# A change to a kernel

A Trainium2 kernel in raw Bass. Each change is traced through the code before it is run; then its result is given, and at the end why.

## The inputs

The reference program's inputs, by name, type and shape:

~~~text
L0_attn_hidden_states: float32 [8, 512, 128]
L0_attn_Wq: float32 [128, 128]
L0_attn_Wk: float32 [128, 128]
L0_attn_Wv: float32 [128, 128]
L0_attn_Wlr: float32 [32, 128]
L0_attn_Wg: float32 [128, 128]
L0_attn_Wo: float32 [128, 128]
L0_attn_cq: float32 [128, 4]
L0_attn_ck: float32 [128, 4]
L0_attn_cv: float32 [128, 4]
L0_attn_W_in_init: float32 [1, 4, 16, 8]
L0_attn_W_out_init: float32 [1, 4, 16, 8]
L0_attn_ln_g: float32 [8]
L0_attn_ln_b: float32 [8]
L0_ffn_W_router: float32 [8, 128]
L0_ffn_W_gate: float32 [8, 512, 128]
L0_ffn_W_up: float32 [8, 512, 128]
L0_ffn_W_down: float32 [8, 128, 512]
L1_attn_in_proj_w: float32 [128, 512]
L1_attn_conv_w: float32 [256, 1, 4]
L1_attn_conv_b: float32 [256]
L1_attn_x_proj_w: float32 [256, 96]
L1_attn_dt_proj_w: float32 [64, 256]
L1_attn_dt_proj_b: float32 [256]
L1_attn_A_log: float32 [256, 16]
L1_attn_D_param: float32 [256]
L1_attn_out_proj_w: float32 [256, 128]
L1_ffn_gate_w: float32 [128, 8]
L1_ffn_gate_b: float32 [8]
L1_ffn_w1: float32 [8, 128, 512]
L1_ffn_b1: float32 [8, 512]
L1_ffn_w2: float32 [8, 512, 128]
L1_ffn_b2: float32 [8, 128]
~~~

## The kernel

This version passes the check below. Parts that the changes do not touch are left out, as marked.

~~~python
from contextlib import ExitStack
import concourse.bass as bass
from concourse import mybir
F32 = mybir.dt.float32
BF16 = mybir.dt.bfloat16
I32 = mybir.dt.int32
U32 = mybir.dt.uint32
ALU = mybir.AluOpType
ACT = mybir.ActivationFunctionType
AX_X = mybir.AxisListType.X
P = 128
B, L, D = 8, 512, 128
T = B * L
NT = T // P
G4 = NT // 4
H, HD, DI, CH = 16, 8, 4, 16
NCH = L // CH
E = 8
F = 512
FC = F // P
CONV = 4
TILES_A = 2 * T // P + E
CAP = int(1.25 * T / E)
CT = CAP // P
DIN, NS, DTR = 256, 16, 64
XD = DTR + 2 * NS
GD = DIN // P
TPS = 3
# ... lines 29 to 34 stand in the diff
    a = ap.unsqueeze(axis)
    shape = list(a.shape)
    shape[axis] = n
    return a.broadcast_to(shape)
def flat(a):
    return a if len(a.shape) == 2 else a.rearrange("p a b -> p (a b)") if len(a.shape) == 3 else a.rearrange("p a b c -> p (a b c)")
class Region:
    def __init__(self, tile):
        self.cols, self.at = flat(tile), 0
    def take(self, *shape):
        n = 1
        for s in shape:
            n *= s
        a = self.cols[:, self.at:self.at + n]
        self.at += n
        assert self.at <= self.cols.shape[1]
        if len(shape) == 2:
            a = a.rearrange("p (a b) -> p a b", a=shape[0])
        if len(shape) == 3:
            a = a.rearrange("p (a b c) -> p a b c", a=shape[0], b=shape[1])
        return a
class Order:
    def __init__(self, eng, sem):
        self.eng, self.sem, self.base, self.n = eng, sem, 0, 0
    def mark(self, ins):
        self.n += 1
        ins.then_inc(self.sem, 1)
        return self.n
    def wait(self, n=None):
        n = self.n if n is None else n
        v = self.base + n
        self.eng.wait_ge(self.sem, v)
    def link(self, ins):
        self.mark(ins)
        self.wait()
# ... lines 70 to 76 left out
def build(nc, d):
    with ExitStack() as ctx:
        def sb(name, shape, dt=F32):
            return ctx.enter_context(nc.sbuf_tensor(name, shape, dt))
        def sem(name):
            return ctx.enter_context(nc.semaphore(name))
        def dram(name, shape):
# ... lines 84 to 90 stand in the diff
        slots_y1 = dram("slots_y1", [E * CAP, D])
        bc_scr = dram("bc_scr", [2 * 2 * NS, L])
        ps = ctx.enter_context(nc.psum_tensor("ps", [P, 8, 512], F32))
        ident = sb("ident", [P, P])
        upper = sb("upper", [P, P])
        ones = sb("ones", [P, P])
# ... lines 97 to 100 left out
        xn = sb("xn", [P, NT, D])
        xnT = sb("xnT", [P, T])
        stats = sb("stats", [P, NT, 6])
        mv = sb("mv", [P, NT, 2])
        rstd = sb("rstd", [P, NT])
        wproj = sb("wproj", [P, 4 * P])
        wlr = sb("wlr", [P, 2 * H])
        wo = sb("wo", [P, D])
        taps = sb("taps", [P, 3, CONV])
        ln_gb = sb("ln_gb", [P, 2])
        wrt = sb("wrt", [P, E])
        wg_a = sb("wg_a", [P, E * F])
        wu_a = sb("wu_a", [P, E * F])
        wd_a = sb("wd_a", [P, E * FC * D])
        cv = sb("cv", [P, 4, L])
        gateT = sb("gateT", [P, T])
        K = sb("K", [P, HD, L])
        V = sb("V", [P, HD, L])
        Q = sb("Q", [P, HD, L])
        O = sb("O", [P, HD, L])
        nrm = sb("nrm", [P, 2, L])
# ... lines 122 to 132 left out
        tl = sb("tl", [P, 3, E])
# ... lines 134 to 145 stand in the diff
        r = Region(xn[:])
        th, hid = r.take(TPS, F), r.take(TPS, F)
# ... lines 148 to 155 left out
        EK, EQ = r.take(DI, CH), r.take(DI, CH)
        VV = r.take(2, HD * CH)
# ... lines 158 to 163 stand in the diff
        WI, WO = sb("WI", [P, 2, DI * HD]), sb("WO", [P, 2, DI * HD])
        MK, MQ, ZK, ZQ = (sb(n, [P, CH]) for n in ("MK", "MQ", "ZK", "ZQ"))
# ... lines 166 to 171 left out
        a_neg, w_rt1, b_rt1, b_e1, b_e2 = r.take(GD, NS), r.take(E), r.take(E), r.take(E, FC), r.take(E)
# ... lines 173 to 201 left out
        x_loaded = sem("x_loaded")
# ... lines 203 to 209 left out
        ln_var = sem("ln_var")
        ln_std = sem("ln_std")
        xn_ready = sem("xn_ready")
        xnT_ps = sem("xnT_ps")
        xnT_copied = sem("xnT_copied")
# ... lines 215 to 231 left out
        logits_ps = sem("logits_ps")
        logits_ready = sem("logits_ready")
        probs_ready = sem("probs_ready")
        mask_ready = sem("mask_ready")
        ranks_ps = sem("ranks_ps")
        slots_ready = sem("slots_ready")
# ... lines 238 to 241 left out
        rec_k = sem("rec_k")
# ... lines 243 to 252 left out
        o_ps = sem("o_ps")
        o_copied = sem("o_copied")
# ... lines 255 to 261 left out
        hidT_copied = sem("hidT_copied")
# ... lines 263 to 275 stand in the diff
        y_gathered = sem("y_gathered")
        mix_ready = sem("mix_ready")
        mix_silu = sem("mix_silu")
        x1_ready = sem("x1_ready")
        out_stored = sem("out_stored")
        w1_loaded = sem("w1_loaded")
# ... lines 282 to 322 left out
        N_W1 = 13
# ... lines 324 to 367 left out
        def _(sp):
# ... lines 369 to 403 left out
            for k in range(TPS):
                sp.wait_ge(xg_used, k + 1)
                sp.dma_start(xg[:, k, :], slots_x[(TPS + k) * P:(TPS + k + 1) * P, :]).then_inc(xg_loaded[k], 16)
            with sp.Fori(1, ROUTED_STEPS - 1) as c:
                for k in range(TPS):
                    sp.wait_ge(xg_used, c * TPS + (k + 1))
                    sp.dma_start(xg[:, k, :], slots_x[bass.ds((c + 1) * (TPS * P) + k * P, P), :]).then_inc(xg_loaded[k], 16)
                    sp.wait_ge(y_copied, c * TPS + (k + 2 - TPS))
                    sp.dma_start(slots_y[bass.ds((c - 1) * (TPS * P) + k * P, P), :], yg[:, k, :]).then_inc(y_stored[k], 16)
# ... lines 413 to 428 stand in the diff
                             (flat(a_neg), "a_log"), (w_rt1, "w_rt1"), (b_rt1, "b_rt1"), (flat(b_e1), "b_e1"),
# ... lines 430 to 435 stand in the diff
                sp.dma_start(xg1[k], slots_x1[bass.ds(e * CAP, CAP), :].rearrange("(i p) c -> p i c", p=P)).then_inc(e1_loaded[k], 16)
# ... lines 437 to 442 left out
            def b_load(c, q):
# ... lines 444 to 447 left out
                at = NS * (c % 2) + q
                sp.dma_start(b_rows[:, 2 * (q % 2):2 * (q % 2) + 2, :].rearrange("p n t -> p (n t)"),
                             pair[at:at + 1, :].partition_broadcast(P).rearrange("p o t -> p (o t)")).then_inc(b_loaded[q % 2], 16)
            def c_load(c, q):
# ... lines 452 to 456 left out
                at = NS // 2 * (c % 2) + NS // 4 + q
# ... lines 458 to 496 left out
        def _(pool):
# ... lines 498 to 532 left out
            def q_product(c):
                pool.wait_ge(p3_ready, c)
                pool.wait_ge(q_ps, c)
                pq_of(pool, c).then_inc(pq_ready, 1)
            def o_product(c):
                pool.wait_ge(qh_ready, c + 1)
                pool.wait_ge(o_ps, c + 1)
                op_of(pool).then_inc(op_ready, 1)
            q_product(FIRST)
            with pool.Fori(FIRST, AFTER - 1) as c:
# ... lines 543 to 563 stand in the diff
            for i in range(NT):
                for j in range(2):
# ... lines 566 to 616 left out
                                                ).then_inc(y1_gathered[g], 16)
# ... lines 618 to 643 stand in the diff
                pe.wait_ge(xnT_copied, b + 1)
# ... lines 645 to 649 left out
                if b >= 1:
                    pe.wait_ge(gate_copied, b)
# ... lines 652 to 658 stand in the diff
                pe.wait_ge(xg_loaded[k], c * 16 - (FIRST - 1) * 16)
                since(pe, y_copied, c * TPS - FIRST * TPS + (k - 2))
                pe.transpose(ps[:, 0, 0:P], xg[:, k, :], ident[:]).then_inc(xg_used, 1)
# ... lines 662 to 694 left out
            def step(c, here, before=False, after=False):
                if here:
                    xg_T(c, 2)
                if before:
                    hid_T(c - 1, 2)
                q_sums(c, 0, 4)
                if before:
                    down(c - 1, 2)
                if here:
                    up(c, 2)
                q_sums(c, 4, HD)
                for k in range(2):
                    if after:
                        xg_T(c + 1, k)
                    if here:
                        hid_T(c, k)
                        down(c, k)
                    if after:
                        up(c + 1, k)
                    if k == 0:
                        o_sums(c)
            with pe.Fori(0, FIRST - 1) as c:
                step(c, False)
            step(FIRST - 1, False, after=True)
            step(FIRST, True, after=True)
# ... lines 720 to 741 stand in the diff
                if p == 0:
                    pe.wait_ge(e1_loaded[k], 48 * (e // 2 + 1))
                since(pe, moe_out, q)
                bank = ps[:, 7, :]
# ... lines 746 to 748 left out
                elif p < 10:
                    f, half = divmod(p - 2, 2)
                    m = pe.matmul(bank[:, 0:CAP // 2], w_e1[k][:, f * P:(f + 1) * P],
                                  xgT1[:, half * (CAP // 2):(half + 1) * (CAP // 2)], start=True, stop=True)
                elif p < 12:
                    half = p - 10
# ... lines 755 to 761 left out
            def inner(r, g):
                bank = ps[:, in_bank(r, g), :]
# ... lines 764 to 848 left out
            inner(0, 1)
# ... lines 850 to 855 stand in the diff
            delta(0, 0)
# ... lines 857 to 866 left out
        def _(act):
# ... lines 868 to 881 left out
            for cu in range(NCU):
# ... lines 883 to 889 left out
                if w == 2:
                    act.wait_ge(gate_ps, b + 1)
                    act.activation(gateT[:, b * L:(b + 1) * L], ps[:, 6, :], ACT.Copy).then_inc(gate_copied, 1)
                    act.wait_ge(lr_ps, b + 1)
                    if b >= 2:
                        act.wait_ge(lr_stored[b % 2], 16 * (b // 2))
# ... lines 896 to 902 stand in the diff
                if n == 1:
                    act.wait_ge(norm2, 1)
                act.activation(TMP, t[:], ACT.Square).then_inc(squared, 1)
            for n in range(2):
                act.wait_ge(norm2, n + 1)
                act.activation(nrm[:, n, :], nrm[:, n, :], ACT.Sqrt).then_inc(norm_root, 1)
# ... lines 909 to 920 left out
            def hT(c, k):
                act.wait_ge(hidT_ps, c * TPS - (FIRST * TPS - k - 1))
                act.activation(hidT[:, k, :], ps[:, 1 + 2 * k, :], ACT.Copy).then_inc(hidT_copied, 1)
            def y(c, k):
                act.wait_ge(y_ps, c * TPS - (FIRST * TPS - k - 1))
                act.wait_ge(y_stored[k], c * 16 - (FIRST - 1) * 16)
                act.activation(yg[:, k, :], ps[:, 0, 0:D], ACT.Copy).then_inc(y_copied, 1)
            def o_copy(c):
                act.wait_ge(o_ps, c + 2)
# ... lines 930 to 936 stand in the diff
                if start:
                    exp(E3[:, DI:2 * DI, :], rec_3, exp_3, temper)
                else:
                    exp(E3, rec_3, exp_3, temper)
                exp(EK, rec_k, exp_k)
                if not start:
                    o_copy(c - 1)
                if before:
                    y(c - 1, 1)
                if here:
                    xT(c, 2)
                if before:
                    hT(c - 1, 2)
                if not last:
                    act.activation(VC, packed(V, c, 1), ACT.Copy).then_inc(v_packed, 1)
                    act.activation(KK, packed(K, c, 2), ACT.Copy).then_inc(k_packed, 1)
                if before:
                    y(c - 1, 2)
                if here:
                    act.preload_act_table(ACT.Silu)
# ... lines 957 to 962 stand in the diff
                    xT(c + 1, 0)
                exp(EQ, rec_q, exp_q)
                if here:
                    hT(c, 0)
                if not last:
                    act.activation(VV.rearrange("p j (e l) -> p e j l", e=HD),
                                   V[:, :, bass.ds(c * CH, 2 * CH)].rearrange("p e (j l) -> p e j l", j=2), ACT.Copy).then_inc(v_pair, 1)
                if here:
                    y(c, 0)
                if after:
# ... lines 973 to 978 stand in the diff
            step(FIRST - 1, False, after=True)
            step(FIRST, True, after=True)
# ... lines 981 to 1011 stand in the diff
                bank = ps[:, 7, :]
# ... lines 1013 to 1015 left out
                elif p < 10:
                    f, half = divmod(p - 2, 2)
                    i = act.activation(hid1[:, f, half * (CAP // 2):(half + 1) * (CAP // 2)], bank[:, 0:CAP // 2], ACT.Relu,
                                       bias=b_e1[:, e, f:f + 1])
                elif p < 12:
                    half = p - 10
                    i = act.activation(yT1[:, half * (CAP // 2):(half + 1) * (CAP // 2)], bank[:, 0:CAP // 2], ACT.Identity,
                                       bias=b_e2[:, e:e + 1])
# ... lines 1024 to 1115 left out
            def scale(g):
# ... lines 1117 to 1124 left out
            for k, g in enumerate(LAST_ORDER):
                if k + 2 < G4:
                    scale(LAST_ORDER[k + 2])
                act.wait_ge(mix_ready, G4 + k + 1)
                v = flat(y1_first)[:, g * 512:(g + 1) * 512]
                act.activation(v, v, ACT.Silu).then_inc(mix_silu, 1)
        @block.vector
# ... lines 1132 to 1138 stand in the diff
                for i in range(NT):
# ... lines 1140 to 1151 stand in the diff
                else:
                    o.link(tt(lg, lgf, bc(b_rt1, 1, NT), ALU.add))
                o.link(dve.tensor_reduce(lmx[:], lg, AX_X, ALU.max))
                tt(lg, lg, bc(lmx[:], 2, E), ALU.subtract).then_inc(logits_ready, 1)
                dve.wait_ge(probs_ready, layer + 1)
# ... lines 1157 to 1169 left out
                for j in range(2):
                    o.mark(tt(w12[:, j, :], top[:, :, j], wsum[:], ALU.mult))
                    o.mark(tt(oh[:, j], bc(iota_e[:], 1, NT), bc(e12[:, j, :], 2, E), ALU.is_equal))
# ... lines 1173 to 1183 stand in the diff
                    o.link(dve.tensor_copy(tl_i[:], tl[:, 0, :]))
# ... lines 1185 to 1206 left out
                o.wait()
# ... lines 1208 to 1211 left out
                o.link(dve.tensor_scalar(kept[:], kept[:], -float(SKIP), float(SKIP), ALU.mult, ALU.add))
# ... lines 1213 to 1219 stand in the diff
                w, s = cu % 3, cu % 4
# ... lines 1221 to 1258 left out
            o.wait()
            o.mark(tt(PP[:, 0:DI], rows(K[:, :, 0:CH]), fast(WI[:, 1, :]), ALU.mult))
            o.wait()
            o.link(red(SK, PP[:, 0:DI], AX_X, ALU.add))
            o.mark(red(MK[:], over_D(SK), AX_X, ALU.max))
            o.mark(red(M3[:, DI:2 * DI], SK, AX_X, ALU.max))
# ... lines 1265 to 1271 stand in the diff
                n0 = c * TPS - FIRST * TPS
                def gated(k):
                    if not routed:
                        return
                    dve.wait_ge(gate_silu, n0 + (k + 1))
# ... lines 1277 to 1283 stand in the diff
                z_3 = o.mark(red(Z3[:, j:], E3[:, j:], AX_X, ALU.add))
                if first:
# ... lines 1286 to 1301 left out
                o.wait(l_k)
                h_k = o.mark(tt(EK, EK, bc(ZK[:], 1, DI), ALU.mult))
                o.wait(n_3)
                if first:
                    w_c = o.mark(dve.tensor_copy(SC[:, :, 0], X[:, DI * HD:2 * DI * HD]))
                else:
# ... lines 1308 to 1313 stand in the diff
                def q_softmax():
                    dve.wait_ge(q_ps, c + 1)
                    m_q = o.mark(red(MQ[:], ps[:, 7, 0:DI * CH].rearrange("p (D l) -> p l D", D=DI), AX_X, ALU.max))
                    o.wait(m_q)
                    tt(EQ, ps[:, 7, 0:DI * CH].rearrange("p (D l) -> p D l", D=DI), bc(MQ[:], 1, DI), ALU.subtract).then_inc(rec_q, 1)
# ... lines 1319 to 1326 left out
                def o_product():
                    dve.wait_ge(qh_ready, c + 1)
                    dve.wait_ge(o_ps, c + 1)
                    op_of(dve).then_inc(op_ready, 1)
# ... lines 1331 to 1341 left out
                o.wait(p_2)
                s_2 = o.mark(red(S2, PP, AX_X, ALU.add))
                o.wait(s_2)
                m_2 = o.mark(red(M2[:], S2, AX_X, ALU.max))
                o.wait(m_2)
# ... lines 1347 to 1352 stand in the diff
                o.wait(z_2)
                r_2 = o.mark(dve.reciprocal(Z2[:], Z2[:]))
# ... lines 1355 to 1364 stand in the diff
                w_1 = o.mark(dve.scalar_tensor_tensor(WI[:, 0, :], GR[:, 0], lr_of(0, c), WI[:, 1, :], ALU.mult, ALU.add))
                dve.wait_ge(pq_ready, c + 1)
                o.wait(w_1)
                w_2 = o.mark(dve.scalar_tensor_tensor(WI[:, 1, :], GR[:, 1], lr_of(0, c), WI[:, 0, :], ALU.mult, ALU.add))
                dve.wait_ge(k_packed, c + 1)
                o.wait(w_2)
# ... lines 1371 to 1374 left out
                o.wait(s_3)
                m_3 = o.mark(red(M3[:], S3, AX_X, ALU.max))
                m_k = o.mark(red(MK[:], over_D(SK), AX_X, ALU.max))
                o.wait(m_k)
                tt(EK, SK, bc(MK[:], 1, DI), ALU.subtract).then_inc(rec_k, 1)
# ... lines 1380 to 1432 stand in the diff
                dve.wait_ge(y0_used, c * NS + NS)
# ... lines 1434 to 1490 left out
            last = None
            for k, g in enumerate((*LAST_ORDER, None)):
                if g is not None:
                    y1, y2 = (flat(a)[:, g * 512:(g + 1) * 512] for a in (y1_first, xnT[:]))
# ... lines 1495 to 1513 left out
    r["ln_gb"] = c(np.stack([np.tile(a["L0_attn_ln_g"], H), np.tile(a["L0_attn_ln_b"], H)], axis=1))
# ... lines 1515 to 1547 left out
~~~

## The check

Each version is built for the chip and then run in the instruction-level simulator with its race detector on. The run must end, and the outputs must be finite and agree with the reference within bounds. A version can fail by a data race, a semaphore race, a deadlock, NaN or inf, wrong values, a read of memory that it has not written, or a refusal by the build. The simulator fills memory that was never written with NaN and refuses most reads of bytes that still belong to an earlier tile.

## Change 1, to the kernel above

~~~diff
--- before.py
+++ after.py
@@ -29,6 +29,8 @@
 ROUTED_STEPS = TILES_A // TPS
 FIRST = 3
 AFTER = FIRST + ROUTED_STEPS
+SPLIT = 3 * P
+PARTS = ((0, SPLIT), (SPLIT, L))
 EPS = 1e-5
 SKIP = 1 << 20
 def bc(ap, axis, n):
@@ -84,7 +86,7 @@
             return nc.dram_tensor(name, shape, F32).ap()
         qkv_scr = dram("qkv_scr", [3, P, T])
         lr_scr = dram("lr_scr", [2 * H, T])
-        o_scr = dram("o_scr", [P, T])
+        o_scr = [dram(f"o_scr{n}", [B * H, HD * (hi - lo)]) for n, (lo, hi) in enumerate(PARTS)]
         slots_x = dram("slots_x", [TILES_A * P, D])
         slots_y = dram("slots_y", [TILES_A * P, D])
         slots_x1 = dram("slots_x1", [E * CAP, D])
@@ -134,12 +136,17 @@
         tl_i = sb("tl_i", [P, E], I32)
         texp = sb("texp", [P, TILES_A])
         texp_i = sb("texp_i", [P, TILES_A], I32)
-        r = Region(O[:])
-        lg, mask, rank, keep = (r.take(NT, E) for _ in range(4))
-        oh, prod = (r.take(2, NT, E) for _ in range(2))
-        tot, inc = (r.take(E, NT) for _ in range(2))
-        tcmp = r.take(TILES_A, E)
-        zero = r.take(4 * D)
+        class Dispatch:
+            def __init__(self, tile):
+                r = Region(tile)
+                self.lg, self.mask, self.rank, self.keep = (r.take(NT, E) for _ in range(4))
+                self.oh, self.prod = (r.take(2, NT, E) for _ in range(2))
+                self.tot, self.inc = (r.take(E, NT) for _ in range(2))
+                self.rest = r
+        route = Dispatch(O[:]), Dispatch(Q[:])
+        tcmp = route[0].rest.take(TILES_A, E)
+        zero = route[0].rest.take(4 * D)
+        logit_bank, rank_bank = (0, 1), (1, 2)
         TMP = xnT[:].rearrange("p (e t) -> p e t", e=HD)
         r = Region(xnT[:])
         xg, xgT, yg = r.take(TPS, D), r.take(TPS, P), r.take(TPS, D)
@@ -158,6 +165,22 @@
         r = Region(LZ)
         OP = r.take(DI, HD, CH)
         S2, S3, E2, E3 = (r.take(2 * DI, CH) for _ in range(4))
+        o_sq = wd_a[:, 0:HD * SPLIT].rearrange("p (e t) -> p e t", e=HD)
+        oT = (wu_a[:, E * F - B * SPLIT:E * F].rearrange("p (b t) -> p b t", b=B),
+              wd_a[:, E * F - B * (L - SPLIT):E * F].rearrange("p (b t) -> p b t", b=B))
+        gate_bt = gateT[:].rearrange("p (b t) -> p b t", b=B)
+        groups = [(k, half) for k in range(L // P) for half in range(2)]
+        group_bank = (1, 2, 3, 4, 5, 6, 0, 7)
+        def group_tiles(g):
+            k, half = groups[g]
+            return [4 * b + k for b in range(4 * half, 4 * half + 4)]
+        def by_group(a, g):
+            k, half = groups[g]
+            return a.rearrange("p (b k) c -> p k b c", k=4)[:, k, 4 * half:4 * half + 4, :]
+        def oT_of(g):
+            k, half = groups[g]
+            n, at = (0, k * P) if k < 3 else (1, 0)
+            return oT[n][:, 4 * half:4 * half + 4, at:at + P], gate_bt[:, 4 * half:4 * half + 4, k * P:(k + 1) * P]
         X = sb("X", [P, 2 * DI * HD])
         r = Region(wproj[:])
         KK, VC = r.take(2 * CH, HD), r.take(CH, HD)
@@ -263,13 +286,16 @@
         y_ps = sem("y_ps")
         y_copied = sem("y_copied")
         y_stored = [sem(f"y_stored{k}") for k in range(TPS)]
+        o_mean_ps = sem("o_mean_ps")
         o_centred = sem("o_centred")
         o_squared = sem("o_squared")
+        o_var_ps = sem("o_var_ps")
         o_var = sem("o_var")
         o_root = sem("o_root")
         o_ready = sem("o_ready")
         o_stored = sem("o_stored")
         oT_loaded = sem("oT_loaded")
+        oT_scaled = sem("oT_scaled")
         oT_ready = sem("oT_ready")
         s_ps = sem("s_ps")
         s_used = sem("s_used")
@@ -413,16 +439,6 @@
             for j in range((ROUTED_STEPS - 2) * TPS, ROUTED_STEPS * TPS):
                 sp.wait_ge(y_copied, j + 2)
                 sp.dma_start(slots_y[j * P:(j + 1) * P, :], yg[:, j % TPS, :]).then_inc(y_stored[j % TPS], 16)
-            sp.wait_ge(o_centred, 1)
-            for g in range(4):
-                sp.dma_start(x[:, 8 * g:8 * g + 8, :],
-                             d["x"].rearrange("(i p) c -> p i c", p=P)[:, 8 * g:8 * g + 8, :]).then_inc(x_loaded, 16)
-            sp.wait_ge(o_ready, 1)
-            for b in range(B):
-                sp.dma_start(o_scr.rearrange("(h e) (b t) -> b h e t", h=H, b=B)[b],
-                             O[b * H:(b + 1) * H, :, :]).then_inc(o_stored, 16)
-            sp.wait_ge(o_stored, 16 * B)
-            sp.dma_start(K[:].rearrange("p a b -> p (a b)"), o_scr).then_inc(oT_loaded, 16)
             sp.wait_ge(y_copied, TILES_A + 1)
             for dst, src in ((w_inp, "w_in1"), (flat(w_x1), "w_x1"), (w_dt1[0:DTR, :], "w_dt1"), (flat(w_o1), "w_o1"),
                              (flat(cw_rows), "conv_rows"), (conv_b1, "conv_b1"), (dt_b1, "dt_b1"), (d_1, "d_1"),
@@ -430,6 +446,18 @@
                              (b_e2, "b_e2")):
                 src = d[src].partition_broadcast(P).rearrange("p o e -> p (o e)") if src in ("b_rt1", "conv_rows") else d[src]
                 sp.dma_start(dst, src).then_inc(w1_loaded, 16)
+            def turn(n):
+                lo, hi = PARTS[n]
+                sp.wait_ge(o_ready, n + 1)
+                sp.dma_start(o_scr[n].rearrange("p (e t) -> p e t", e=HD), O[:, :, lo:hi]).then_inc(o_stored, 16)
+                sp.wait_ge(o_stored, 16 * (n + 1))
+                sp.dma_start(oT[n], o_scr[n].rearrange("(b h) (e t) -> (h e) b t", h=H, e=HD)).then_inc(oT_loaded, 16)
+            turn(0)
+            sp.wait_ge(o_ps, NCH + 1)
+            for g in range(4):
+                sp.dma_start(x[:, 8 * g:8 * g + 8, :],
+                             d["x"].rearrange("(i p) c -> p i c", p=P)[:, 8 * g:8 * g + 8, :]).then_inc(x_loaded, 16)
+            turn(1)
             def expert_loads(e, k):
                 sp.dma_start(w_e1[k], d["w_e1"][bass.ds(e * P, P), :]).then_inc(e1_loaded[k], 16)
                 sp.dma_start(flat(w_e2[k]), d["w_e2"][:, bass.ds(e * FC * D, FC * D)]).then_inc(e1_loaded[k], 16)
@@ -543,21 +571,22 @@
                 o_product(c)
                 q_product(c + 1)
             o_product(AFTER - 1)
+            q_product(AFTER)
             def gather(lo, hi):
                 for i in range(lo, hi):
                     for j, dst in enumerate((xn[:], xnT[:].rearrange("p (i c) -> p i c", c=D))):
                         pool.indirect_dma_start(out=dst[:, i, :], out_offset=None, in_=slots_y,
                                                 in_offset=bass.IndirectOffsetOnAxis(ap=sl_put[:, j, i:i + 1], axis=0)
                                                 ).then_inc(y_gathered, 16)
+            for k in range(TPS):
+                pool.wait_ge(y_stored[k], 16 * (ROUTED_STEPS + 1))
             beside = 5
-            for c in range(AFTER, NCH):
-                pool.wait_ge(rec_k, c + 1)
-                if c == AFTER:
-                    for k in range(TPS):
-                        pool.wait_ge(y_stored[k], 16 * (ROUTED_STEPS + 1))
-                gather(beside * (c - AFTER), beside * (c + 1 - AFTER))
-            gather(beside * (NCH - AFTER), NT)
-            pool.wait_ge(oT_ready, 1)
+            for c in range(AFTER, NCH - 1):
+                gather(beside * (c - AFTER), beside * (c - AFTER) + 2)
+                o_product(c)
+                q_product(c + 1)
+                gather(beside * (c - AFTER) + 2, beside * (c + 1 - AFTER))
+            gather(beside * (NCH - 1 - AFTER), NT)
             pool.wait_ge(y_gathered, 16 * 2 * NT)
             pool.wait_ge(slots_ready, 2)
             pool.wait_ge(xn_ready, 2 * NT)
@@ -618,26 +647,23 @@
         @block.tensor
         def _(pe):
             pe.wait_ge(consts_ready, 6)
-            def transposes(layer):
-                for g in range(G4):
-                    n = layer * G4 + g
-                    if n >= 2:
-                        pe.wait_ge(xnT_copied, n - 1)
-                    for j in range(4):
-                        i = 4 * g + j
-                        pe.wait_ge(xn_ready, layer * NT + i + 1)
-                        t = pe.transpose(ps[:, g % 2, j * P:(j + 1) * P], xn[:, i, :], ident[:])
-                    t.then_inc(xnT_ps, 1)
-            def router(layer, w):
-                pe.wait_ge(xnT_copied, (layer + 1) * G4)
-                for i in range(NT):
-                    m = pe.matmul(ps[:, 0, i * E:(i + 1) * E], xnT[:, i * P:(i + 1) * P], w, start=True, stop=True)
-                m.then_inc(logits_ps, 1)
+            def logits(layer, tiles, w):
+                for i in tiles:
+                    m = pe.matmul(ps[:, logit_bank[layer], i * E:(i + 1) * E], xnT[:, i * P:(i + 1) * P], w, start=True, stop=True)
+                return m
+            def ranks(layer):
                 pe.wait_ge(mask_ready, layer + 1)
-                mk = mask.rearrange("p i e -> p (i e)")
-                pe.matmul(ps[:, 1, 0:NT * E], upper[:], mk, start=True, stop=True).then_inc(ranks_ps, 1)
-                pe.matmul(ps[:, 0, 0:NT * E], ones[:], mk, start=True, stop=True).then_inc(ranks_ps, 1)
-            transposes(0)
+                mk = route[layer].mask.rearrange("p i e -> p (i e)")
+                pe.matmul(ps[:, rank_bank[layer], 0:NT * E], upper[:], mk, start=True, stop=True).then_inc(ranks_ps, 1)
+                pe.matmul(ps[:, logit_bank[layer], 0:NT * E], ones[:], mk, start=True, stop=True).then_inc(ranks_ps, 1)
+            for g in range(G4):
+                if g >= 2:
+                    pe.wait_ge(xnT_copied, g - 1)
+                for j in range(4):
+                    i = 4 * g + j
+                    pe.wait_ge(xn_ready, i + 1)
+                    t = pe.transpose(ps[:, g % 2, j * P:(j + 1) * P], xn[:, i, :], ident[:])
+                t.then_inc(xnT_ps, 1)
             pe.wait_ge(w_loaded, 16 * 7)
             for b in range(B):
                 rhs = xnT[:, b * L:(b + 1) * L]
@@ -652,7 +678,9 @@
                     pe.wait_ge(lr_copied, b)
                 pe.matmul(ps[:, 6, :], wproj[:, 3 * P:4 * P], rhs, start=True, stop=True).then_inc(gate_ps, 1)
                 pe.matmul(ps[0:2 * H, 7, :], wlr[:], rhs, start=True, stop=True).then_inc(lr_ps, 1)
-            router(0, wrt[:])
+            pe.wait_ge(xnT_copied, G4)
+            logits(0, range(NT), wrt[:]).then_inc(logits_ps, 1)
+            ranks(0)
             pe.wait_ge(slots_ready, 1)
             pe.wait_ge(we_loaded, 16 * 3)
             def xg_T(c, k):
@@ -720,22 +748,54 @@
             with pe.Fori(FIRST + 1, AFTER - 1) as c:
                 step(c, True, before=True, after=True)
             step(AFTER - 1, True, before=True)
+            def over_e(a, bank, n):
+                for e in range(HD):
+                    m = pe.matmul(ps[:, bank, 0:n], ident[:], a[:, e, :], start=(e == 0), stop=(e == HD - 1))
+                return m
+            def o_mean(n, bank):
+                lo, hi = PARTS[n]
+                pe.wait_ge(o_copied, hi // CH + 1)
+                over_e(O[:, :, lo:hi], bank, hi - lo).then_inc(o_mean_ps, 1)
+            def o_variance(n, bank):
+                lo, hi = PARTS[n]
+                pe.wait_ge(o_squared, n + 1)
+                over_e(o_sq[:, :, 0:hi - lo], bank, hi - lo).then_inc(o_var_ps, 1)
+            def attention_out(g):
+                pe.wait_ge(oT_ready, g + 1)
+                a = oT_of(g)[0]
+                for j in range(4):
+                    m = pe.matmul(ps[:, group_bank[g], j * P:(j + 1) * P], a[:, j, :], wo[:], start=True, stop=True)
+                m.then_inc(s_ps, 1)
+            def turn(g):
+                pe.wait_ge(xn_ready, NT + 4 * g + 4)
+                pe.wait_ge(s_used, g + 1)
+                for j, i in enumerate(group_tiles(g)):
+                    t = pe.transpose(ps[:, group_bank[g], j * P:(j + 1) * P], xn[:, i, :], ident[:])
+                t.then_inc(xnT_ps, 1)
+            def route_group(g):
+                pe.wait_ge(xnT_copied, G4 + g + 1)
+                m = logits(1, group_tiles(g), w_rt1)
+                if g == G4 - 1:
+                    m.then_inc(logits_ps, 1)
+            o_mean(0, 1)
             step(AFTER, False, before=True)
-            with pe.Fori(AFTER + 1, NCH) as c:
+            o_variance(0, 2)
+            for c in range(AFTER + 1, NCH - 1):
                 step(c, False)
-            pe.wait_ge(oT_ready, 1)
-            oT = K[:].rearrange("p a b -> p (a b)")
+            for g in range(6):
+                attention_out(g)
+            step(NCH - 1, False)
+            o_mean(1, 0)
+            o_variance(1, 7)
+            pe.wait_ge(w1_loaded, 16 * N_W1)
             for g in range(G4):
-                if g >= 2:
-                    pe.wait_ge(s_used, g - 1)
-                for j in range(4):
-                    i = 4 * g + j
-                    m = pe.matmul(ps[:, 1 + g % 2, j * P:(j + 1) * P], oT[:, i * P:(i + 1) * P], wo[:], start=True, stop=True)
-                m.then_inc(s_ps, 1)
-            transposes(1)
-            pe.wait_ge(w1_loaded, 16 * N_W1)
-            router(1, w_rt1)
-            pe.wait_ge(slots_ready, 2)
+                turn(g)
+                if g >= 1:
+                    route_group(g - 1)
+                if g == 3:
+                    attention_out(6)
+                    attention_out(7)
+            route_group(G4 - 1)
             def piece(q):
                 e, p = divmod(q, PIECES)
                 k = e % 2
@@ -850,6 +910,7 @@
             pe.wait_ge(conv1_done, 2)
             inner(0, 2)
             inner(0, 3)
+            ranks(1)
             pe.wait_ge(res_ready, 2)
             low_rank(0, 0)
             pe.wait_ge(xd_copied, 1)
@@ -896,7 +957,7 @@
                     act.activation(LR[0:2 * H, b % 2, :], ps[0:2 * H, 7, :], ACT.Copy).then_inc(lr_copied, 1)
             silu(NCU - 1)
             act.wait_ge(logits_ready, 1)
-            act.activation(lg, lg, ACT.Exp).then_inc(probs_ready, 1)
+            act.activation(route[0].lg, route[0].lg, ACT.Exp).then_inc(probs_ready, 1)
             act.wait_ge(heads_loaded, 16 * 4 * B)
             act.wait_ge(logits_ps, 1)
             for n, t in enumerate((K, Q)):
@@ -930,7 +991,7 @@
                 act.activation(O[:, :, bass.ds(c * CH, CH)], ps[:, 7, 0:HD * CH].rearrange("p (d l) -> p d l", d=HD), ACT.Copy).then_inc(o_copied, 1)
             def packed(a, c, n):
                 return a[:, :, bass.ds(c * CH, n * CH)].rearrange("p e t -> p t e")
-            def step(c, here, before=False, after=False, start=False, last=False):
+            def step(c, here, before=False, after=False, start=False, last=False, early=None, late=None):
                 def exp(t, ready, done, scale=1.0):
                     act.wait_ge(ready, c + 1)
                     act.activation(t, t, ACT.Exp, scale=scale).then_inc(done, 1)
@@ -957,6 +1018,8 @@
                     for k in range(TPS):
                         silu_gate(c, k)
                     act.preload_act_table(ACT.Exp)
+                if early:
+                    early()
                 if not last:
                     exp(E2, rec_2, exp_2, temper)
                 if after:
@@ -973,6 +1036,8 @@
                     xT(c + 1, 1)
                 if here:
                     hT(c, 1)
+                if late:
+                    late()
             step(0, False, start=True)
             with act.Fori(1, FIRST - 1) as c:
                 step(c, False)
@@ -981,31 +1046,72 @@
             with act.Fori(FIRST + 1, AFTER - 1) as c:
                 step(c, True, before=True, after=True)
             step(AFTER - 1, True, before=True)
-            step(AFTER, False, before=True)
-            with act.Fori(AFTER + 1, NCH - 1) as c:
-                step(c, False)
+            def o_square(n):
+                lo, hi = PARTS[n]
+                act.wait_ge(o_centred, n + 1)
+                act.activation(o_sq[:, :, 0:hi - lo], O[:, :, lo:hi], ACT.Square).then_inc(o_squared, 1)
+            def o_deviation(n):
+                lo, hi = PARTS[n]
+                act.wait_ge(o_var, n + 1)
+                act.activation(nrm[:, 0, lo:hi], nrm[:, 0, lo:hi], ACT.Sqrt).then_inc(o_root, 1)
+            def first_deviation():
+                act.preload_act_table(ACT.Sqrt)
+                o_deviation(0)
+                act.preload_act_table(ACT.Exp)
+            def oT_scale(gs):
+                for g in gs:
+                    act.wait_ge(oT_loaded, 16 * (g // 6 + 1))
+                    a = oT_of(g)[0]
+                    act.activation(a, a, ACT.Identity, scale=ln_gb[:, 0:1], bias=ln_gb[:, 1:2]).then_inc(oT_scaled, 1)
+            def decay_rates():
+                act.wait_ge(w1_loaded, 16 * N_W1)
+                o.link(act.activation(a_neg, a_neg, ACT.Exp))
+                o.link(act.activation(a_neg, a_neg, ACT.Copy, scale=-1.0))
+            step(AFTER, False, before=True, late=lambda: o_square(0))
+            step(AFTER + 1, False, early=first_deviation)
+            step(AFTER + 2, False, early=decay_rates, late=lambda: oT_scale(range(6)))
+            step(AFTER + 3, False)
             step(NCH - 1, False, last=True)
             o_copy(NCH - 1)
-            act.wait_ge(o_centred, 1)
-            for k in range(TPS):
-                act.wait_ge(y_stored[k], 16 * (ROUTED_STEPS + 1))
-            act.activation(V[:], O[:], ACT.Square).then_inc(o_squared, 1)
-            act.wait_ge(o_var, 1)
-            act.activation(nrm[:, 0, :], nrm[:, 0, :], ACT.Sqrt).then_inc(o_root, 1)
-            for g in range(G4):
-                act.wait_ge(mix_ready, g + 1)
-                v = flat(xn[:])[:, g * 512:(g + 1) * 512]
-                act.activation(v, v, ACT.Silu).then_inc(mix_silu, 1)
-            act.wait_ge(w1_loaded, 16 * N_W1)
-            act.wait_ge(ln_var, 2)
-            act.activation(rstd[:], rstd[:], ACT.Sqrt).then_inc(ln_std, 1)
-            for g in range(G4):
+            def mix_silus(gs):
+                for g in gs:
+                    act.wait_ge(mix_ready, g + 1)
+                    v = xn[:, 4 * g:4 * g + 4, :]
+                    act.activation(v, v, ACT.Silu).then_inc(mix_silu, 1)
+            def ln_root(g):
+                act.wait_ge(ln_var, g + 2)
+                v = by_group(rstd[:].unsqueeze(2), g)
+                act.activation(v, v, ACT.Sqrt).then_inc(ln_std, 1)
+            def xnT_copy(g):
+                k, half = groups[g]
                 act.wait_ge(xnT_ps, G4 + g + 1)
-                act.activation(xnT[:, g * 512:(g + 1) * 512], ps[:, g % 2, :], ACT.Copy).then_inc(xnT_copied, 1)
-            o.link(act.activation(a_neg, a_neg, ACT.Exp))
-            o.link(act.activation(a_neg, a_neg, ACT.Copy, scale=-1.0))
+                act.activation(xnT[:].rearrange("p (b k t) -> p k b t", b=B, k=4)[:, k, 4 * half:4 * half + 4, :],
+                               ps[:, group_bank[g], :].rearrange("p (b t) -> p b t", b=4), ACT.Copy).then_inc(xnT_copied, 1)
+            act.preload_act_table(ACT.Silu)
+            mix_silus(range(4))
+            o_square(1)
+            mix_silus(range(4, G4))
+            act.preload_act_table(ACT.Sqrt)
+            o_deviation(1)
+            ln_root(0)
+            ln_root(1)
+            xnT_copy(0)
+            ln_root(2)
+            xnT_copy(1)
+            ln_root(3)
+            xnT_copy(2)
+            ln_root(4)
+            oT_scale((6, 7))
+            xnT_copy(3)
+            ln_root(5)
+            xnT_copy(4)
+            xnT_copy(5)
+            ln_root(6)
+            ln_root(7)
+            xnT_copy(6)
+            xnT_copy(7)
             act.wait_ge(logits_ready, 2)
-            act.activation(lg, lg, ACT.Exp).then_inc(probs_ready, 1)
+            act.activation(route[1].lg, route[1].lg, ACT.Exp).then_inc(probs_ready, 1)
             def piece(q):
                 e, p = divmod(q, PIECES)
                 act.wait_ge(moe_ps, q + 1)
@@ -1132,7 +1238,7 @@
         def _(dve):
             o = Order(dve, dve_order)
             tt = dve.tensor_tensor
-            def layernorm(layer):
+            def layernorm():
                 for i in range(NT):
                     o.mark(dve.bn_stats(stats[:, i, :], x[:, i, :]))
                 o.wait()
@@ -1140,12 +1246,14 @@
                     o.mark(dve.bn_aggr(mv[:, i, :], stats[:, i, :]))
                 o.wait()
                 dve.tensor_scalar_add(rstd[:], mv[:, :, 1], EPS).then_inc(ln_var, 1)
-                dve.wait_ge(ln_std, layer + 1)
+                dve.wait_ge(ln_std, 1)
                 o.link(dve.reciprocal(rstd[:], rstd[:]))
                 for i in range(NT):
                     dve.tensor_scalar(xn[:, i, :], x[:, i, :], mv[:, i, 0:1], rstd[:, i:i + 1], ALU.subtract, ALU.mult).then_inc(xn_ready, 1)
             def dispatch(layer):
-                lgf = ps[:, 0, 0:NT * E].rearrange("p (i e) -> p i e", e=E)
+                r = route[layer]
+                lg, mask, rank, keep, oh, prod, tot, inc = r.lg, r.mask, r.rank, r.keep, r.oh, r.prod, r.tot, r.inc
+                lgf = ps[:, logit_bank[layer], 0:NT * E].rearrange("p (i e) -> p i e", e=E)
                 dve.wait_ge(logits_ps, layer + 1)
                 if layer == 0:
                     o.link(dve.tensor_copy(lg, lgf))
@@ -1173,11 +1281,11 @@
                 o.wait()
                 tt(mask, oh[:, 0], oh[:, 1], ALU.add).then_inc(mask_ready, 1)
                 dve.wait_ge(ranks_ps, 2 * layer + 2)
-                o.link(dve.tensor_copy(tot, ps[:, 0, 0:NT * E].rearrange("p (i e) -> p e i", e=E)))
+                o.link(dve.tensor_copy(tot, ps[:, logit_bank[layer], 0:NT * E].rearrange("p (i e) -> p e i", e=E)))
                 o.link(dve.tensor_tensor_scan(flat(inc), flat(first_of_e[:]), flat(tot), 0.0, ALU.mult, ALU.add))
                 o.link(tt(tot, inc, tot, ALU.subtract))
                 o.link(tt(rank, tot.rearrange("p e i -> p i e"),
-                          ps[:, 1, 0:NT * E].rearrange("p (i e) -> p i e", e=E), ALU.add))
+                          ps[:, rank_bank[layer], 0:NT * E].rearrange("p (i e) -> p i e", e=E), ALU.add))
                 if layer == 0:
                     o.link(dve.tensor_scalar(tl[:, 0, :], inc[:, :, NT - 1], float(P - 1), 1.0 / P, ALU.add, ALU.mult))
                     o.link(dve.tensor_scalar_add(tl[:, 0, :], tl[:, 0, :], -0.5 + 0.5 / P))
@@ -1213,7 +1321,7 @@
                 o.link(tt(slot[:], slot[:], kept[:], ALU.add))
                 dve.tensor_copy(sl_put[:], slot[:]).then_inc(slots_ready, 1)
             dve.wait_ge(x_loaded, 64)
-            layernorm(0)
+            layernorm()
             dve.wait_ge(w_loaded, 16 * 7)
             dve.tensor_scalar_add(taps[:, :, 3], taps[:, :, 3], 1.0).then_inc(taps_ready, 1)
             for cu in range(NCU):
@@ -1265,7 +1373,7 @@
             o.wait()
             tt(EK, SK, bc(MK[:], 1, DI), ALU.subtract).then_inc(rec_k, 1)
             tt(E3[:, DI:2 * DI, :], SK, bc(M3[:, DI:2 * DI], 2, CH), ALU.subtract).then_inc(rec_3, 1)
-            def step(c, routed, first=False, last=False):
+            def step(c, routed, first=False, last=False, alone=False, early=None, late=None):
                 ts = bass.ds(c * CH, CH)
                 kc, vc = K[:, :, ts], V[:, :, ts]
                 lr_of = lambda j, c: LR[:, j, bass.ds(c * CH, 1)]
@@ -1277,7 +1385,7 @@
                     dve.wait_ge(gu_ps, n0 * 2 + (2 * k + 2))
                     tt(hid[:, k, :], th[:, k, :], ps[:, 2 + 2 * k, :], ALU.mult).then_inc(hid_ready, 1)
                 o.wait(o.n)
-                if not routed:
+                if alone:
                     pq_of(dve, c).then_inc(pq_ready, 1)
                 dve.wait_ge(exp_3, c + 1)
                 j = DI if first else 0
@@ -1308,6 +1416,8 @@
                     w_c = o.mark(dve.scalar_tensor_tensor(SC[:, :, 0], GR[:, 2], lr_of(1, c - 1), WO[:, 1, :], ALU.mult, ALU.add))
                 o.wait(h_k)
                 x_k = o.mark(tt(steps_of(SC)[:, :, :, 1:CH + 1], bc(vc, 1, DI), bc(EK, 2, HD), ALU.mult))
+                if early:
+                    early()
                 dve.wait_ge(op_ready, c + 1)
                 o.wait(x_k)
                 run = o.mark(dve.tensor_tensor_scan(flat(CS), flat(seg[:]), flat(SC), 0.0, ALU.mult, ALU.add))
@@ -1347,6 +1457,8 @@
                 tt(E2, S2, bc(M2[:], 2, CH), ALU.subtract).then_inc(rec_2, 1)
                 q_softmax()
                 gated(0)
+                if late:
+                    late()
                 dve.wait_ge(exp_2, c + 1)
                 z_2 = o.mark(red(Z2[:], E2, AX_X, ALU.add))
                 g_2 = o.mark(tt(G2, bc(kc, 1, 2 * DI), bc(E2, 2, HD), ALU.mult))
@@ -1355,10 +1467,10 @@
                 q_apply(q_sum())
                 o.wait(g_2)
                 s_2 = o.mark(red(both(GR[:, 0:2]), G2, AX_X, ALU.add))
-                if routed:
+                if alone:
+                    o_product()
+                else:
                     gated(1)
-                else:
-                    o_product()
                 o.wait(s_2)
                 n_2 = o.mark(tt(both(GR[:, 0:2]), both(GR[:, 0:2]), bc(Z2[:], 2, HD), ALU.mult))
                 o.wait(n_2)
@@ -1380,53 +1492,101 @@
                 tt(E3, S3, bc(M3[:], 2, CH), ALU.subtract).then_inc(rec_3, 1)
                 gated(2)
             PER_R = PER_P = 30
-            step(0, False, first=True)
-            for lo, hi, routed in ((1, FIRST, False), (FIRST, AFTER, True), (AFTER, NCH - 1, False)):
+            step(0, False, first=True, alone=True)
+            for lo, hi, routed in ((1, FIRST, False), (FIRST, AFTER, True)):
                 first, per = o.total(), PER_R if routed else PER_P
                 with dve.Fori(lo, hi) as c:
                     o.loop(c, first - lo * per, per)
-                    step(c, routed)
+                    step(c, routed, alone=not routed)
                 o.end(first, per, hi - lo)
+            def o_centre(n):
+                lo, hi = PARTS[n]
+                dve.wait_ge(o_mean_ps, n + 1)
+                dve.scalar_tensor_tensor(O[:, :, lo:hi], bc(ps[:, (1, 0)[n], 0:hi - lo], 1, HD), -1.0 / HD, O[:, :, lo:hi],
+                                         ALU.mult, ALU.add).then_inc(o_centred, 1)
+            def o_var_of(n):
+                lo, hi = PARTS[n]
+                dve.wait_ge(o_var_ps, n + 1)
+                dve.tensor_scalar(nrm[:, 0, lo:hi], ps[:, (2, 7)[n], 0:hi - lo], 1.0 / HD, EPS, ALU.mult, ALU.add).then_inc(o_var, 1)
+            def o_scale(n):
+                lo, hi = PARTS[n]
+                dve.wait_ge(o_root, n + 1)
+                o.link(dve.reciprocal(nrm[:, 0, lo:hi], nrm[:, 0, lo:hi]))
+                tt(O[:, :, lo:hi], O[:, :, lo:hi], bc(nrm[:, 0, lo:hi], 1, HD), ALU.mult).then_inc(o_ready, 1)
+            def gates(gs):
+                for g in gs:
+                    dve.wait_ge(oT_scaled, g + 1)
+                    a, gate = oT_of(g)
+                    tt(a, a, gate, ALU.mult).then_inc(oT_ready, 1)
+            step(AFTER, False, late=lambda: o_centre(0))
+            step(AFTER + 1, False, early=lambda: o_var_of(0), late=lambda: o_scale(0))
+            step(AFTER + 2, False)
+            step(AFTER + 3, False, late=lambda: gates(range(6)))
             step(NCH - 1, False, last=True)
             o.wait()
-            dve.wait_ge(o_copied, NCH + 1)
-            dT = lambda a: a.rearrange("p e t -> p t e")
-            o.link(dve.tensor_reduce(nrm[:, 0, :], dT(O[:]), AX_X, ALU.add))
-            o.link(dve.tensor_scalar(nrm[:, 0, :], nrm[:, 0, :], 1.0 / HD, None, ALU.mult))
-            tt(O[:], O[:], bc(nrm[:, 0, :], 1, HD), ALU.subtract).then_inc(o_centred, 1)
-            dve.wait_ge(o_squared, 1)
-            o.link(dve.tensor_reduce(nrm[:, 0, :], dT(V[:]), AX_X, ALU.add))
-            dve.tensor_scalar(nrm[:, 0, :], nrm[:, 0, :], 1.0 / HD, EPS, ALU.mult, ALU.add).then_inc(o_var, 1)
-            dve.wait_ge(o_root, 1)
-            o.link(dve.reciprocal(nrm[:, 0, :], nrm[:, 0, :]))
-            tt(O[:], O[:], bc(nrm[:, 0, :], 1, HD), ALU.mult).then_inc(o_ready, 1)
-            def combine(g, y1, y2):
-                r = lambda a: flat(a)[:, g * 512:(g + 1) * 512].rearrange("p (i c) -> p i c", c=D)
-                a, b2 = r(y1), r(y2)
+            def combine(g):
+                a, b2 = xn[:, 4 * g:4 * g + 4, :], xnT[:].rearrange("p (i c) -> p i c", c=D)[:, 4 * g:4 * g + 4, :]
+                dve.wait_ge(y_gathered, 16 * 2 * 4 * (g + 1))
                 o.mark(tt(a, a, bc(w12[:, 0, 4 * g:4 * g + 4], 2, D), ALU.mult))
                 o.link(tt(b2, b2, bc(w12[:, 1, 4 * g:4 * g + 4], 2, D), ALU.mult))
                 tt(a, a, b2, ALU.add).then_inc(mix_ready, 1)
-            dve.wait_ge(y_gathered, 16 * 2 * NT)
-            for g in range(G4):
-                combine(g, xn[:], xnT[:])
-            oT = K[:].rearrange("p a b -> p (a b)")
-            dve.wait_ge(oT_loaded, 16)
-            o.link(dve.tensor_scalar(oT, oT, ln_gb[:, 0:1], ln_gb[:, 1:2], ALU.mult, ALU.add))
-            tt(oT, oT, gateT[:], ALU.mult).then_inc(oT_ready, 1)
-            dve.wait_ge(x_loaded, 128)
-            for g in range(G4):
-                v = flat(xn[:])[:, g * 512:(g + 1) * 512]
-                xs = x[:, 4 * g:4 * g + 4, :].rearrange("p i c -> p (i c)")
+            def add_group(g):
+                v, xs = by_group(xn[:], g), by_group(x[:], g)
                 dve.wait_ge(s_ps, g + 1)
-                dve.wait_ge(mix_silu, g + 1)
-                i = tt(v, v, ps[:, 1 + g % 2, :], ALU.mult)
-                i.then_inc(s_used, 1)
+                dve.wait_ge(mix_silu, G4)
+                tt(v, v, ps[:, group_bank[g], :].rearrange("p (b c) -> p b c", b=4), ALU.mult).then_inc(s_used, 1)
                 dve.wait_ge(s_used, g + 1)
-                tt(xs, xs, v, ALU.add).then_inc(x1_ready, 1)
-            dve.wait_ge(x1_ready, G4)
+                return o.mark(tt(xs, xs, v, ALU.add))
+            def group_stats(g, added):
+                o.wait(added)
+                for i in group_tiles(g):
+                    o.mark(dve.bn_stats(stats[:, i, :], x[:, i, :]))
+                o.wait()
+                for i in group_tiles(g):
+                    o.mark(dve.bn_aggr(mv[:, i, :], stats[:, i, :]))
+                o.wait()
+                dve.tensor_scalar_add(by_group(rstd[:].unsqueeze(2), g), by_group(mv[:], g)[:, :, 1:2], EPS).then_inc(ln_var, 1)
+            def group_norm(g):
+                dve.wait_ge(ln_std, g + 2)
+                v = by_group(rstd[:].unsqueeze(2), g)
+                o.link(dve.reciprocal(v, v))
+                for i in group_tiles(g):
+                    dve.tensor_scalar(xn[:, i, :], x[:, i, :], mv[:, i, 0:1], rstd[:, i:i + 1], ALU.subtract, ALU.mult).then_inc(xn_ready, 1)
             dve.wait_ge(w1_loaded, 16 * N_W1)
             tt(w_cv, cw_rows, bc(w_inp[:, 0:DIN], 1, CONV), ALU.mult).then_inc(w_cv_ready, 1)
-            layernorm(1)
+            for g in range(3):
+                combine(g)
+            o_centre(1)
+            for g in range(3, G4):
+                combine(g)
+            o_var_of(1)
+            dve.wait_ge(x_loaded, 128)
+            a0 = add_group(0)
+            a1 = add_group(1)
+            o_scale(1)
+            group_stats(0, a0)
+            group_stats(1, a1)
+            group_norm(0)
+            a = add_group(2)
+            group_norm(1)
+            group_stats(2, a)
+            a = add_group(3)
+            group_norm(2)
+            group_stats(3, a)
+            a = add_group(4)
+            group_norm(3)
+            group_stats(4, a)
+            a = add_group(5)
+            gates((6, 7))
+            group_norm(4)
+            group_stats(5, a)
+            a6 = add_group(6)
+            group_norm(5)
+            a7 = add_group(7)
+            group_stats(6, a6)
+            group_stats(7, a7)
+            group_norm(6)
+            group_norm(7)
             dispatch(1)
             def finish(c, s):
                 dve.wait_ge(y1_used, units_before(c) + units(c))
~~~

### Trace

1. The diff, in order.
 - Constants: SPLIT = 384, PARTS = (0,384),(384,512). `o_scr` becomes two DRAM tensors.
 - `Dispatch`: router scratch in `O` (layer 0) and `Q` (layer 1), with `logit_bank`, `rank_bank`.
 - Views: `o_sq` in `wd_a` 0:3072, `oT[0]` in `wu_a` 1024:4096, `oT[1]` in `wd_a` 3072:4096; group helpers and banks (1..6,0,7).
 - Semaphores: `o_mean_ps`, `o_var_ps`, `oT_scaled` added.
 - SP: weight loads first, then `turn(0)`, the x reload, `turn(1)`.
 - Pool: products for chunks 27 to 30, gathers interleaved; the waits on `rec_k` and `oT_ready` go.
 - PE: `over_e` sums, per-group projection, transpose and logits; `ranks(1)` moved after `inner(0, 3)`.
 - ACT: callbacks in the tail steps, per-group roots and copies.
 - DVE: `alone`, callbacks, per-group combine, norm and add. `combine(g)` gets its own `y_gathered` wait.

2. Sizes. `Dispatch` takes 4·256 + 2·512 + 2·256 = 2560 columns of 4096. Layer 0 adds `tcmp` 72·8 = 576 and `zero` 512, making 3648. Both fit. The views in `wd_a` meet at 3072 without overlap. `oT[0]` is 8·384 = 3072 wide and ends at 4096.

3. Is `O` complete when `o_mean(0, 1)` reads columns 0:384? ROUTED_STEPS = 24, so AFTER = 27 and NCH = 32. `o_copy(c)` waits for `o_ps` at c+2, and the final old wait was NCH+1 = 33, so chunk c leaves `o_copied` at c+2. The new wait is 384/16+1 = 25, which is chunk 23, the last chunk of the part. The second part waits for 33. Closed by `pe.wait_ge(o_copied, hi // CH + 1)`.

4. Does that chain cycle through the engines? DVE centres late in step 27 on `o_mean_ps` 1. ACT squares late in step 27 on `o_centred` 1. PE's `o_variance(0, 2)` follows its step 27. DVE's `o_var_of(0)` is early in step 28, ACT's root early in step 28, and DVE's `o_scale(0)` late in step 28. SP turns on `o_ready` 1, ACT scales late in step 29, DVE gates late in step 30, and PE projects groups 0 to 5 after step 30. Each wait looks back to an earlier point of the other queue. `o_centre` has one PSUM and one SBUF tensor input, which is legal for VectorE.

5. Do the two `oT_loaded` increments mix? The second load needs `o_ready` 2, which DVE gives after `gates(range(6))`; those gates wait on `oT_scaled`, which ACT gave after `oT_loaded` 16. The first load is complete before the second is issued. `o_stored` is waited for between the turns. The `x_loaded` wait at 128 is the full total of eight loads. These close.

6. Pool products. `q_product(27)` follows `o_product(26)`, and the loop c = 27..30 makes `o_product(c)`, `q_product(c + 1)`, ending with `q_product(31)`. DVE no longer makes `pq_of` in these steps since `alone` is False, so each count has one maker. The `last` branch holding chunk 31's output product lies in lines left out.

7. The gathers. Pool runs `gather(0,2)`, then `(2,5)`, `(5,7)`, `(7,10)`, and so on to 20, then `gather(20, 32)`. Each tile i issues two `indirect_dma_start` calls, both with `.then_inc(y_gathered, 16)`. No wait on `y_gathered` stands between them; the only one on Pool is for 16·2·32 = 1024 after the last. In particular the last 12 tiles are 24 DMAs issued back to back on one semaphore.

8. What does DVE wait for? The old code had `dve.wait_ge(y_gathered, 16 * 2 * NT)`, the full total, which no subset can meet. The new `combine(g)` has `dve.wait_ge(y_gathered, 16 * 2 * 4 * (g + 1))`: 128 for g = 0, 640 for g = 4, 768 for g = 5, 1024 only for g = 7. It then reads and rewrites `xn[:, 4g:4g+4]` and the same tiles of `xnT`.

9. Can 768 be met by other increments than those of tiles 0 to 23? Tiles 20 to 31 can be in flight together. The Trainium skill's DMA page says a semaphore's 16 comes from engines that finish independently, and that with two DMAs in flight on one semaphore a wait for the earlier total can pass through the later one's early increments. Thus 15 of tile 23's increments plus one of tile 24's give the same 768, leaving part of tile 23 stale. The same holds for 128: tiles 4 and up may be issued while tiles 0 to 3 are outstanding, as nothing on Pool waits for the latter.

10. Does something else order it? Queue order does not: that page says DMAs through the same engine and queue are not ordered in completion, and the completion semaphore is the means. DVE reaches `combine(0)` after step 31, whose work depends on Pool's products. A product orders instruction issue on Pool, not the landing of its gathers. `mix_ready` and `mix_silu` come only after `combine`. The printed layer-1 gather uses `y1_gathered[g]`, one semaphore per group, which has no such mixing. The suspicion stands.

11. The ACT, DVE and PE tail. ACT's `ln_root(0)` waits for `ln_var` 2 after layer 0's 1. `group_norm(g)` waits for g+2. PE reaches `attention_out(6)` after `turn(3)` and `route_group(2)`; it needs `oT_ready` 7 from `gates((6, 7))`, which needs ACT's `oT_scale((6, 7))`, placed before `xnT_copy(3)`. ACT's `ln_root(4)` before that needs DVE's `group_stats(4)`, whose inputs are groups already projected. `xnT_copy(4)` needs `turn(4)` after `attention_out(7)`. No cycle appears.

12. Banks in the tail. Logits of layer 1 go to bank 1, which group 0 filled with its transposes. `route_group(0)` waits for `xnT_copied` G4+1 = 9, so the copy out is finished. `turn(g)` overwrites its group's bank only after `s_used` g+1. `o_variance(1, 7)` uses bank 7 after `o_copied` 33. These close.

13. `ranks(1)` now follows the wait for `conv1_done` 2, and logits sit in bank 1 while `inner` runs. The maker of `conv1_done` and `in_bank` are left out, as are the homes of the early weight loads. No finding rests on them.

14. Weighing. The certain fault in the printed lines is the partial wait on `y_gathered` shared by in-flight gathers: seven of eight thresholds can be met by different increments. It is a fault of the semaphore itself, met at `combine` before router 1 starts; stale reads of `xn` and `xnT` would be its consequence. With the race detector on, the forecast is a semaphore race, with a data race as the nearest alternative name.

Verdict before the run: it fails with a semaphore race (chance of passing: 8 in 100).

### Result

The version failed with a semaphore race.

~~~text
SemaphoreRace: DVE (I-7296) waits for semaphore $187 y_gathered >= 128, which can be met by Pool (I-869) (incremented it to 16), Pool (I-872) (incremented it to 32), Pool (I-875) (incremented it to 48), Pool (I-878) (incremented it to 64), Pool (I-887) (incremented it to 80), Pool (I-890) (incremented it to 96), Pool (I-893) (incremented it to 112), Pool (I-896) (incremented it to 128) and also by Pool (I-1037) (incremented it to 784), Pool (I-1040) (incremented it to 800), Pool (I-1043) (incremented it to 816), Pool (I-1046) (incremented it to 832), Pool (I-1049) (incremented it to 848), Pool (I-1052) (incremented it to 864), Pool (I-1055) (incremented it to 880), Pool (I-1058) (incremented it to 896): on hardware the wait may pass after either.
~~~

## Trying a fix

Steps 8 and 9 found this. DVE's wait for 128 on `y_gathered` belongs to `combine(0)`; Pool's increments to 16..128 are tiles 0 to 3, and those to 784..896 are tiles 24 to 27, still unordered against them. Later gathers need another semaphore or an issue after the landing.

~~~diff
--- before.py
+++ after.py
@@ -300,5 +300,5 @@
         s_ps = sem("s_ps")
         s_used = sem("s_used")
-        y_gathered = sem("y_gathered")
+        y_gathered = [sem(f"y_gathered{k}") for k in range(2)]
         mix_ready = sem("mix_ready")
         mix_silu = sem("mix_silu")
@@ -575,8 +575,11 @@
             def gather(lo, hi):
                 for i in range(lo, hi):
+                    g = i // 4
+                    if i % 4 == 0 and g >= 2:
+                        pool.wait_ge(y_gathered[g % 2], 16 * 2 * 4 * (g // 2))
                     for j, dst in enumerate((xn[:], xnT[:].rearrange("p (i c) -> p i c", c=D))):
                         pool.indirect_dma_start(out=dst[:, i, :], out_offset=None, in_=slots_y,
                                                 in_offset=bass.IndirectOffsetOnAxis(ap=sl_put[:, j, i:i + 1], axis=0)
-                                                ).then_inc(y_gathered, 16)
+                                                ).then_inc(y_gathered[g % 2], 16)
             for k in range(TPS):
                 pool.wait_ge(y_stored[k], 16 * (ROUTED_STEPS + 1))
@@ -588,5 +591,6 @@
                 gather(beside * (c - AFTER) + 2, beside * (c + 1 - AFTER))
             gather(beside * (NCH - 1 - AFTER), NT)
-            pool.wait_ge(y_gathered, 16 * 2 * NT)
+            for k in range(2):
+                pool.wait_ge(y_gathered[k], 16 * NT)
             pool.wait_ge(slots_ready, 2)
             pool.wait_ge(xn_ready, 2 * NT)
@@ -1527,5 +1531,5 @@
             def combine(g):
                 a, b2 = xn[:, 4 * g:4 * g + 4, :], xnT[:].rearrange("p (i c) -> p i c", c=D)[:, 4 * g:4 * g + 4, :]
-                dve.wait_ge(y_gathered, 16 * 2 * 4 * (g + 1))
+                dve.wait_ge(y_gathered[g % 2], 16 * 2 * 4 * (g // 2 + 1))
                 o.mark(tt(a, a, bc(w12[:, 0, 4 * g:4 * g + 4], 2, D), ALU.mult))
                 o.link(tt(b2, b2, bc(w12[:, 1, 4 * g:4 * g + 4], 2, D), ALU.mult))
~~~

Groups alternate between two semaphores, and Pool issues a group only after the previous one on its semaphore has landed. Every later increment therefore follows those counted; each semaphore ends at 512. The added Pool waits depend only on issued DMAs, so no cycle arises. One more semaphore is needed, which probably fits. A left-out use of `y_gathered`, or a data race in the tail hidden by this fault, remains the main risk. Chance of passing: 66 in 100.

The patched version passed the check.

The run confirms, in the simulator only as the patched version was not run on a chip, that two alternating semaphores and Pool's waits remove the race. The patch cures the fault and keeps the combines per group. It gives up overlap: at most two groups of gathers are in flight, and Pool's products from `o_product(29)` on are issued after such waits. The renamed semaphore and the waits were tested together.

## Why change 1 failed

The deciding rule is in the Trainium skill's DMA page: DMAs in flight on one semaphore can fill an earlier DMA's count, seen on trn2 as stale partitions. An increment that a wait did not count, but that can fill its threshold in place of one counted, is safe only when it is ordered after that wait or after the increments counted. Before the change the lines were protected by waiting for `16 * 2 * NT` = 1024, which only all 64 DMAs reach. A chip could read stale `xn` or `xnT`; that outcome was not run for this kernel.

The trace in hindsight. Steps 7 to 9 decided it. Step 9 worked mainly on 768, but also named 128, the value reported. Step 9 has a false count: tile 23 has two DMAs and so 32 increments, and with tiles 0 to 22 complete (736) it takes 31 of them plus one of tile 24's to give 768, not 15 plus one, which give 752. Its conclusion holds, with 15 read as those of tile 23's second DMA. Steps 6 and 13 left points to left-out lines (the `last` branch, `conv1_done`, `in_bank`) and said so. The patched version changes only `y_gathered` and its waits, so the doubts about the output product of chunk 31, the tail's waits and the moved `ranks(1)` are settled for the simulator, not for a chip.

To carry over. When a wait for the full total of a semaphore shared by many in-flight DMAs is split into partial totals, check whether later DMAs can fill each threshold. Here two semaphores used by alternate groups, with each group issued only after the previous one on its semaphore had landed, made the split sound.
